# A change to a kernel

A Trainium2 kernel in raw Bass. Each change is traced through the code before it is run; then its result is given, and at the end why.

## The inputs

From the reference program:

~~~python
kernel_name = 'mk_recurrent_d1_jaxref_r8_c8ed87'
_drawn_inputs = setup_inputs
def setup_inputs(seed: int=0):
    np.random.seed(seed)
    _w = jnp.asarray
    def _L0_attn_setup():
        import jax, jax.numpy as jnp
        import numpy as np
        EMBED = 512
        H = 32
        KV = 8
        D = EMBED // H
        REP = H // KV
        def _rope(t, cos, sin):
            t = t.reshape(*t.shape[:-1], 2, D // 2)
            t1, t2 = (t[..., 0, :], t[..., 1, :])
            return jnp.concatenate([t1 * cos - t2 * sin, t1 * sin + t2 * cos], axis=-1)
        key = jax.random.key(seed)
        ks = jax.random.split(key, 7)
        B, S = (1, 256)
        x = jax.random.normal(ks[0], (B, S, EMBED), dtype=jnp.float32)
        wq = jax.random.normal(ks[1], (EMBED, EMBED), dtype=jnp.float32) * 0.02
        bq = jax.random.normal(ks[2], (EMBED,), dtype=jnp.float32) * 0.02
        wk = jax.random.normal(ks[3], (EMBED, KV * D), dtype=jnp.float32) * 0.02
        bk = jax.random.normal(ks[4], (KV * D,), dtype=jnp.float32) * 0.02
        wv = jax.random.normal(ks[5], (EMBED, KV * D), dtype=jnp.float32) * 0.02
        bv = jax.random.normal(ks[6], (KV * D,), dtype=jnp.float32) * 0.02
        return {'x': x, 'wq': wq, 'bq': bq, 'wk': wk, 'bk': bk, 'wv': wv, 'bv': bv}
    _L0_attn_in = _L0_attn_setup()
    def _L0_ffn_setup():
        import jax, jax.numpy as jnp
        import numpy as np
        C_CLAMP = 0.5
        EPS = 1e-06
        key = jax.random.key(seed)
        ks = jax.random.split(key, 6)
        B_, S, D, O, R, E = (4, 256, 512, 512, 16, 8)
        x = jax.random.normal(ks[0], (B_, S, D), dtype=jnp.float32)
        W = jax.random.normal(ks[1], (O, D), dtype=jnp.float32) * (1.0 / np.sqrt(D))
        b = jax.random.normal(ks[2], (O,), dtype=jnp.float32) * 0.01
        A = jax.random.normal(ks[3], (E, D, R), dtype=jnp.float32) * (1.0 / np.sqrt(D))
        Bm = jax.random.normal(ks[4], (E, R, O), dtype=jnp.float32) * (1.0 / np.sqrt(R))
        p_scores = jax.random.uniform(ks[5], (E,), dtype=jnp.float32)
        return {'x': x, 'W': W, 'b': b, 'A': A, 'B': Bm, 'p_scores': p_scores}
    _L0_ffn_in = _L0_ffn_setup()
    _d = {'L0_attn_x': _L0_attn_in['x'], 'L0_attn_wq': _L0_attn_in['wq'], 'L0_attn_bq': _L0_attn_in['bq'], 'L0_attn_wk': _L0_attn_in['wk'], 'L0_attn_bk': _L0_attn_in['bk'], 'L0_attn_wv': _L0_attn_in['wv'], 'L0_attn_bv': _L0_attn_in['bv'], 'L0_ffn_W': _L0_ffn_in['W'], 'L0_ffn_b': _L0_ffn_in['b'], 'L0_ffn_A': _L0_ffn_in['A'], 'L0_ffn_B': _L0_ffn_in['B'], 'L0_ffn_p_scores': _L0_ffn_in['p_scores']}
    _x0 = _d['L0_attn_x']
    _d['L0_attn_x'] = jax.random.normal(jax.random.fold_in(jax.random.key(seed), 1), (1, 1024, 512), dtype=_x0.dtype)
    del _x0
    return _d
def setup_inputs(seed=0):
    import zlib
    import numpy as np
    out = dict(_drawn_inputs(seed))
    spreads = {}
    factors = {'L0_attn_wq': 8.0,
     'L0_attn_bq': 8.0,
     'L0_attn_wk': 8.0,
     'L0_attn_bk': 8.0,
     'L0_attn_wv': 4.183,
     'L0_ffn_W': 2.852,
     'L0_ffn_b': 25.559,
     'L0_ffn_A': 5.79,
     'L0_ffn_B': 5.755,
     'L0_ffn_p_scores': 8.0,
     'L0_attn_bv': 4.493}
    for name, (base, spread) in spreads.items():
        noise = np.random.default_rng([zlib.crc32(name.encode()), seed]).standard_normal(out[name].shape)
        drawn = base * np.exp(spread * noise) if base else spread * noise
        out[name] = jnp.asarray(drawn.astype(out[name].dtype))
    for name, factor in factors.items():
        out[name] = (out[name] * factor).astype(out[name].dtype)
    return out
~~~

## The kernel

This version passes the check below. Parts that the changes do not touch are left out, as marked.

~~~python
from contextlib import ExitStack
import numpy as np
import concourse.bass as bass
from concourse import mybir
from concourse.alu_op_type import AluOpType as ALU
F32 = mybir.dt.float32
BF16 = mybir.dt.bfloat16
F32R = mybir.dt.float32r
ACT = mybir.ActivationFunctionType
AX = mybir.AxisListType
P = 128
S = 1024
E = 512
H, KV = 32, 8
D = E // H
REP = H // KV
NT = S // P
NE = E // P
HALF = S // 2
TH = NT // 2
CHUNKS = H // KV
RANK = 128
PARTS, PART_BUFS, FIRST = 2, 3, 3
Q_SLOTS = (0, 0, 1)
K_SLOTS = (0, 1, 0)
ROWS = 64
# ... lines 27 to 29 left out
VC = 32
PB = 4
# ... lines 32 to 34 left out
PJ = ([("xT", t, "act") for t in range(4)]
      + [("k", 0, "dve"), ("xT", 4, "act"), ("xT", 5, "act"), ("q", (0, 0), "dve"), ("xT", 6, "act"), ("xT", 7, "act"),
         ("k", 1, "dve"), ("q", (0, 1), "dve")]
      + [("rows of q", h, "act") for h in range(REP)]
# ... lines 39 to 48 stand in the diff
def emptied(n):
    who = PJ[n][2]
    return who, sum(w == who for _, _, w in PJ[:n + 1])
# ... lines 52 to 83 left out
LAST = KV - 1
PAIRED = (0, 2, 1, 3)
LAST_RING, LAST_MAX1 = 4, 8
BANK_C, BANK_Z, BANK_M = 2, (3, 0), 1
LAST_BANK_M = (4, "out1", 5, 6, "out0", 7, "tail")
SPLITS = {4: ((0, 1), (2,)), 5: ((3, 4), ()), 6: ((5, 6), (7, 8, 9))}
PIECE_U, PIECE_B = 2 * NE, 2 * NE + 1
PART_PAIRS = ((0, 0), (0, 1), (1, 0))
# ... lines 92 to 99 left out
def build(nc, x, wq, wk, wv, biases, bv, wT, b, A, B, p_sc, cosT, sinT, ident, identb, ones, out):
    ctx = ExitStack()
    with ctx:
        def sb(name, shape, dt=F32):
# ... lines 104 to 143 stand in the diff
        def part(n, which):
            if n < FIRST:
                return qA[:, n // 2, 2, 2 * (n % 2) + which, :]
# ... lines 147 to 161 stand in the diff
        vg = sb("vg", [P, 2, NT, VC])
        id_sb = sb("id_sb", [P, P])
        idb_sb = sb("idb_sb", [P, P], BF16)
        b_sb = sb("b_sb", [P, E])
        bv_sb = sb("bv_sb", [P, KV * D])
        bias = sb("bias", [P, CHUNKS + 1, 2])
        p_sb = sb("p_sb", [RANK, 1])
# ... lines 169 to 173 left out
        gam = sb("gam", [P, NT, 2])
# ... lines 175 to 180 left out
        sm = ctx.enter_context(nc.psum_tensor("sm", [P, 4, HALF], F32))
        st = ctx.enter_context(nc.psum_tensor("st", [P, 3, HALF], F32))
        oT = ctx.enter_context(nc.psum_tensor("oT", [P, HALF], F32))
        def last_bank(n):
            return sm[:, BANK_C, :] if n % LAST_RING == 3 else st[:, n % LAST_RING, :]
        def pj(n):
            return oT[:, :] if n % 4 == 3 else st[:, n % 4, :]
        x_in = [sem(f"x_in{t}") for t in range(NT)]
        wk_in, wq0_in, wq_in, wv_in, tab_in, ffn_in, small_in = (sem(n) for n in (
            "wk_in", "wq0_in", "wq_in", "wv_in", "tab_in", "ffn_in", "small_in"))
        id_in, ones_set = sem("id_in"), sem("ones_set")
        zeros_set, wq_put = sem("zeros_set"), sem("wq_put")
# ... lines 193 to 195 left out
        xn_done = sem("xn_done")
        pj_full, pj_act, pj_dve = sem("pj_full"), sem("pj_act"), sem("pj_dve")
        cos_mul, swapped, sin_mul = sem("cos_mul"), sem("swapped"), sem("sin_mul")
        rotated, part1, part2 = (sem(n) for n in ("rotated", "part1", "part2"))
        stacked = [sem(f"stacked{n}") for n in range(2 + 2 * CHUNKS)]
# ... lines 201 to 206 stand in the diff
        sm_full, sm_free = sem("sm_full"), sem("sm_free")
        st_full, st_free = sem("st_full"), sem("st_free")
        max_both, max_hi, max_parts, max_in = sem("max_both"), sem("max_hi"), sem("max_parts"), sem("max_in")
        v_ready, pv_done = sem("v_ready"), sem("pv_done")
        heads_out, sums_inv, heads_scaled, heads_gated, group_done = (sem(n) for n in (
            "heads_out", "sums_inv", "heads_scaled", "heads_gated", "group_done"))
        turned_out = sem("turned_out")
        dense3_full, dense3_free = sem("dense3_full"), sem("dense3_free")
        late_high, late_low = sem("late_high"), sem("late_low")
# ... lines 216 to 218 left out
        z_full, z_free, m_full, m_free = (sem(n) for n in ("z_full", "z_free", "m_full", "m_free"))
        last_gated, stored = sem("last_gated"), sem("stored")
        halves = [(kind, i) for kind, i, _ in PJ if kind in "kq"]
        def late_part(n, which):
            place, slot = 1 + n // 5, 2 * (n % 5) + which
            if slot < 2 * REP:
# ... lines 225 to 232 stand in the diff
        def dense(t):
            return z_sb[:, t, :] if t < TH else late_gate[:, t - TH, :]
        LATE = (KV - 1) * REP * D
        def load_tables(queue, odd):
# ... lines 237 to 246 left out
        def _(sp):
            for t in range(NT):
                sp.dma_start(x_sb[:, t, :], x[t * P:(t + 1) * P, :]).then_inc(x_in[t], 16)
            wq_v = wq.rearrange("(c p) n -> p c n", p=P)
# ... lines 251 to 258 stand in the diff
            sp.dma_start(B_sb[:, :], B).then_inc(ffn_in, 16)
            sp.dma_start(b_sb[:, :], b.partition_broadcast(P)).then_inc(ffn_in, 16)
# ... lines 261 to 285 left out
            for n, (kind, i) in enumerate(halves):
# ... lines 287 to 303 left out
                for slot in sorted(range(len(of_slot)), key=lambda k: of_slot[k]):
                    sp.wait_ge((part1, part2)[of_slot[slot]], n + 1)
                    for odd in range(2):
                        rows = slice(odd * ROWS + slot * D, odd * ROWS + (slot + 1) * D)
                        if kind == "k":
                            to = kA[rows, :, i * HALF:(i + 1) * HALF]
                        else:
# ... lines 311 to 323 stand in the diff
                sp.wait_ge(max_in, 16 * (2 * g + 2))
                maxima_row(g + 1, 0)
            low_maxima(0)
            sp.wait_ge(last_free, LAST_MAX1 + 1)
            sp.wait_ge(max_in, 16 * (2 * LAST + 1))
# ... lines 329 to 343 left out
        def _(pool):
            for n, v in enumerate((-0.5, 0.5, -1.0, 0.0)):
                pool.memset(consts[:, n:n + 1], v).then_inc(const_set, 1)
            pool.memset(vg[:, :, :, D + 1:VC], 0.0).then_inc(const_set, 1)
            pool.memset(vg[:, :, :, D:D + 1], 2.0).then_inc(const_set, 1)
# ... lines 349 to 356 stand in the diff
                pool.wait_ge(eps_added, t + 1)
                pool.tensor_tensor(rstd[:, t:t + 1], mv[:, t, 1:2], consts[:, 0:1], ALU.pow).then_inc(rstd_done, 1)
# ... lines 359 to 365 left out
            for slot in range(len(Q_SLOTS)):
                at = slice(slot * D, (slot + 1) * D)
                to = put_col[:, Q_SLOTS[slot], 1:, :].rearrange("p h (a r) -> p h a r", a=2)
                pool.tensor_copy(to[:, :, :, at], came).then_inc(columns_set, 1)
                for odd in range(2):
                    to = put_col[:, K_SLOTS[slot], 0, odd * ROWS:(odd + 1) * ROWS]
# ... lines 372 to 378 left out
            def low_part(n):
                pool.wait_ge(part1, n + 1)
                pool.tensor_tensor(part(n, 1), rotated_at(n), part(n, 0).bitcast(F32),
                                   ALU.subtract).then_inc(part2, 1)
            rope_sum(0)
            for n in range(len(halves) - 2):
# ... lines 385 to 390 stand in the diff
                    pool.wait_ge(diff_hi, 1)
                    pool.tensor_tensor(difference_part(1), difference, difference_part(0).bitcast(F32),
                                       ALU.subtract).then_inc(diff_lo, 1)
# ... lines 394 to 429 left out
            split(len(halves) - 2)
            gamma(1)
            split(len(halves) - 1)
            pool.wait_ge(pj_dve, emptied(PJ_AT["v", 1])[1])
# ... lines 434 to 441 stand in the diff
                pool.wait_ge(turned_out, n + 1)
                pool.tensor_tensor(sums, came[:, :, :, D], consts[:, 2:3].unsqueeze(2).broadcast_to((P, TH, REP)),
                                   ALU.pow).then_inc(sums_inv, 1)
                pool.wait_ge(sums_inv, n + 1)
                pool.tensor_tensor(to.rearrange("p t (h d) -> p t h d", h=REP), came[:, :, :, 0:D],
                                   sums.unsqueeze(3).broadcast_to((P, TH, REP, D)), ALU.mult).then_inc(heads_scaled, 1)
            def finish(g, half, n, gate_at):
                pool.wait_ge(heads_scaled, 2 * g + half + 1)
                cols = bass.ds(g * (REP * D), REP * D)
                ts = slice(half * TH, (half + 1) * TH)
                pool.tensor_tensor(gated[:, :, :], scaled[:, :, :], gate_at[:, :, cols],
                                   ALU.mult).then_inc(heads_gated, 1)
                pool.wait_ge(heads_gated, n + 1)
# ... lines 455 to 460 stand in the diff
                                   ALU.subtract).then_inc(late_low, 1)
            def step(g, first=False):
                early, later = SPLITS.get(g, ((), ()))
                if not first:
# ... lines 465 to 470 left out
                maxima(0, 2 * g + 3, 2 * g + 1,
                       (pj_full, PJ_AT["max0", 0] + 1) if first else (st_full, st_max0(g - 1) + 1))
                for n in later:
                    split_late(n)
# ... lines 475 to 480 stand in the diff
            for g in range(1, LAST):
# ... lines 482 to 489 stand in the diff
                pool.tensor_tensor(x_sb[:, t, 0:LATE], x_sb[:, t, 0:LATE], held, ALU.add).then_inc(late_added, 1)
            group_values(LAST)
# ... lines 492 to 501 left out
        def _(act):
            act.dma_start(id_sb[:, :], ident).then_inc(id_in, 16)
            act.dma_start(wk_sb[:, :, :], wk.rearrange("(c p) n -> p c n", p=P)).then_inc(wk_in, 16)
            act.dma_start(z_sb[:, :, 0:P], wq.rearrange("(c p) n -> p c n", p=P)[:, :, 0:P]).then_inc(wq0_in, 16)
            load_tables(act, 0)
            for t in range(NT):
# ... lines 508 to 513 stand in the diff
                    act.wait_ge(first_put[1], 48)
                if n >= FIRST + PART_BUFS:
                    act.wait_ge(stacked[n - PART_BUFS], 16 * SLOT_DMAS)
                act.activation(part(n, 0), rotated_at(n), ACT.Copy).then_inc(part1, 1)
            def put_k(what, i):
# ... lines 519 to 521 left out
                act.activation(k_first[rows, :], pj(e)[rows, :], ACT.Copy).then_inc(pj_act, 1)
            def put_q():
                for h in range(REP):
                    e = PJ_AT["rows of q", h]
                    act.wait_ge(pj_full, e + 1)
# ... lines 527 to 536 stand in the diff
                    act.wait_ge(sm_free, 2 * (e - 1))
                act.activation(relus[:, e % 2, :], sm[:, 2 * e % 4, :], ACT.Relu).then_inc(relu_done, 1)
            def gate_tanh_of(t):
                act.wait_ge(gate_in, t + 1)
                act.activation(m_sb[:, t % 3, :], dense(t), ACT.Tanh, scale=0.5).then_inc(gate_tanh, 1)
# ... lines 542 to 547 stand in the diff
                    act.wait_ge(norm_done, norms_in)
                act.activation(junk[:, 1, :], pj(n), ACT.Square,
                               accum_out=norms[:, t, 1:2]).then_inc(norm_done, 1)
                act.activation(m_sb[:, t % 3, :], pj(n), ACT.Copy).then_inc(pj_act, 1)
# ... lines 552 to 565 left out
            act.wait_ge(diff_done, 1)
            act.activation(difference_part(0), difference, ACT.Copy).then_inc(diff_hi, 1)
# ... lines 568 to 573 stand in the diff
                    cast(waiting)
                    waiting = None
                if (kind, i) == ("z", 2):
                    square_of_m(2, 4)
                    square_of_m(3, 5)
                for r in range(rows):
# ... lines 580 to 589 stand in the diff
                    cast(waiting)
                    waiting = None
# ... lines 592 to 608 left out
            def step(g, first=False):
                for s in range(16):
                    for h in range(REP):
# ... lines 612 to 621 left out
                        if 4 * s + h == MAX0_AT:
                            act.wait_ge(st_full, st_max0(g) + 1)
                            act.wait_ge(max_in, 16 * (2 * g + 1))
                            act.activation(maxT[:, 0, :], st[:, st_max0(0) % 3, :].bitcast(BF16)[0:32, 0:P],
                                           ACT.Copy).then_inc(st_free, 1)
                        act.wait_ge(st_full, st_score(g, s, h) + 1)
# ... lines 628 to 635 stand in the diff
                                       scale=float(D) ** -0.5).then_inc(st_free, 1)
                        if first and (s, h) == (0, 2):
# ... lines 638 to 645 stand in the diff
                            evacuate(blocks_through(g, NT - 1), 0, None if first else (sm_full, sm_out0(g - 1) + 1))
            step(0, first=True)
            for g in range(1, LAST):
                step(g)
            for s in range(2 * NT):
# ... lines 651 to 656 left out
                for k, h in enumerate(PAIRED):
                    act.wait_ge(last_full, last_score(s, k) + 1)
                    act.activation(probs[:, s % PB, h, :], last_bank(last_score(s, k)), ACT.Exp,
                                   scale=float(D) ** -0.5).then_inc(last_free, 1)
# ... lines 661 to 669 left out
        def _(dve):
# ... lines 671 to 729 left out
            def gate_sum(t):
                dve.wait_ge(gamma_done, t + 1)
                if t < TH:
                    dve.wait_ge(pj_act, emptied(PJ_AT["m", t])[1])
                dve.scalar_tensor_tensor(dense(t), m_sb[:, t % 3, :], gam[:, t, 0:1], dense(t),
                                         ALU.mult, ALU.add).then_inc(gate_in, 1)
            def gate(t):
# ... lines 737 to 744 stand in the diff
                dve.tensor_tensor(z_sb[:, t, :], pj(e), b_sb[:, :], ALU.add).then_inc(pj_dve, 1)
# ... lines 746 to 762 stand in the diff
                    add_b(i)
            def scale_heads(what, n, to, done):
                use = LAST_BANK_M.index(what)
                bank = sm[:, BANK_M, :].rearrange("p (t h c) -> p t h c", t=TH, h=REP)
# ... lines 767 to 777 left out
            def group(g, first=False):
                for j in range(64):
# ... lines 780 to 782 left out
                        both_halves(g, 0)
                    row_max(g, j, 2 if j in (OUT1_AT - 1, OUT0_AT - 1) else 1)
# ... lines 785 to 794 stand in the diff
            both_halves(LAST - 1, 1)
            def late_dense(t):
                unread = uT[:, 0:HALF]
                use = LAST_BANK_M.index(t)
                dve.wait_ge(z_full, t - TH + 1)
                dve.tensor_tensor(dense(t), sm[:, BANK_Z[t % 2], :], b_sb[:, :], ALU.add).then_inc(z_free, 1)
# ... lines 801 to 820 left out
            gate(6)
            gate_sum(7)
            gate(7)
# ... lines 824 to 831 stand in the diff
        def _(pe):
            def claim(n):
                if n >= 4:
                    who, count = emptied(n - 4)
                    pe.wait_ge(pj_act if who == "act" else pj_dve, count)
            def project(kind, i, weight, columns, moving, rows=0):
                n = PJ_AT[kind, i]
                claim(n)
                for c in range(NE):
                    mm = pe.matmul(pj(n), weight[:, c, columns], moving[:, c, :], start=(c == 0), stop=(c == NE - 1))
                    if c == NE - 1:
                        mm.then_inc(pj_full, 1)
# ... lines 844 to 849 stand in the diff
                claim(n)
                for c in range(NE):
                    mm = pe.transpose(pj(n)[:, c * P:(c + 1) * P], xn[:, t % 2, c * P:(c + 1) * P], id_sb[:, :])
                mm.then_inc(pj_full, 1)
# ... lines 854 to 859 left out
            def project_values(hh):
                n = PJ_AT["v", hh]
                claim(n)
                for t in range(TH):
                    for c in range(NE):
                        mm = pe.matmul(pj(n)[:, t * P:(t + 1) * P], xT[:, hh, c, t * P:(t + 1) * P], wv_sb[:, c, :],
                                       start=(c == 0), stop=(c == NE - 1))
                mm.then_inc(pj_full, 1)
            def put_rows(kind, i):
# ... lines 869 to 872 left out
                for which in range(PARTS):
# ... lines 874 to 876 left out
                    else:
                        of = halves.index(("k", i) if kind == "rows of k" else ("q", (0, 0)))
# ... lines 879 to 924 left out
            def next_maximum():
                e = next(entries)
                if e == 0:
                    pe.wait_ge(pj_act, emptied(PJ_AT["rows of d", 0])[1])
                if e % 16 == 0:
                    pe.wait_ge(first_put[e // 16], 48)
                if e < 16 and e % TH == 0:
                    pe.wait_ge(pj_act, emptied(PJ_AT["rows of q", e // TH])[1])
                elif e == 16:
                    pe.wait_ge(stacked[3], 16 * SLOT_DMAS)
                half, h, qt = e // 16, (e % 16) // TH, e % TH
                for kh in range(2):
                    n = 2 * e + kh
                    if n >= 4:
                        pe.wait_ge(sm_free, n - 3)
                    if kh == 0:
                        queries = qA[0:KR, half, 0, h, qt * P:(qt + 1) * P]
                    else:
                        queries = q_first[:, half, h, qt * P:(qt + 1) * P]
                    pe.matmul(sm[:, n % 4, :], queries, k_first[kh * ROWS:kh * ROWS + KR, :],
                              start=True, stop=True).then_inc(sm_full, 1)
# ... lines 946 to 972 stand in the diff
                    claim(n)
                    pe.wait_ge(max_parts, 1)
                    turn_maxima(pj(n), 0).then_inc(pj_full, 1)
            pe.wait_ge(const_set, 6)
            def dense3(part):
# ... lines 978 to 985 stand in the diff
                claim(4 + max(n for n in range(len(PJ)) if n % 4 == bank))
            for n in (0, *range(2, len(halves) - 2)):
                pe.wait_ge(stacked[n], 16 * SLOT_DMAS)
            def values(g, half, b):
# ... lines 990 to 998 left out
                for kt, first_col, end_col in block_parts(b):
                    cols = slice(first_col, end_col)
                    for h in range(REP):
                        mm = pe.matmul(oT[h * VC:(h + 1) * VC, cols], vg[:, g % 2, kt, :],
# ... lines 1003 to 1005 left out
            def turn_heads(half, bank, n_heads):
                pe.wait_ge(heads_out, n_heads)
                for t in range(TH):
                    mm = pe.transpose(bank[:, t * P:(t + 1) * P], heads[half][:, t * P:(t + 1) * P], id_sb[:, :])
# ... lines 1010 to 1187 left out
~~~

## The check

Each version is built for the chip and then run in the instruction-level simulator with its race detector on. The run must end, and the outputs must be finite and agree with the reference within bounds. A version can fail by a data race, a semaphore race, a deadlock, NaN or inf, wrong values, a read of memory that it has not written, or a refusal by the build. The simulator fills memory that was never written with NaN and refuses most reads of bytes that still belong to an earlier tile. The race detector takes semaphore waits and drains, with what follows from them, as order. Queue order serves between TensorE's matmuls and transposes, except in the row-tile case below; on another engine it does not order a compute instruction's write after an earlier compute instruction's read, whatever the distance. It also counts as data races, when nothing orders them, two engines on one PSUM bank and 32-partition quadrant, reads included; two matmuls from different row tiles of one tiling mode into one bank and quadrant; and two Pool instructions in which different Q7 cores both read or both write the same 16 partitions, the cores being counted from each operand's start partition. A wait on an engine's compute instruction covers its earlier compute instructions. Most reads of SBUF or PSUM bytes last written under another tensor's name are refused, padding included.

## Change 1, to the kernel above

~~~diff
--- before.py
+++ after.py
@@ -39,10 +39,14 @@
       + [("v", 0, "dve"), ("rows of k", 1, "act"), ("rows of d", 0, "act")])
 MIXED = [("q", (1, 0), 2), ("v", 1, 0), ("q", (1, 1), 3), ("u", 0, 3), ("q", (2, 0), 3), ("u", 1, 3), ("q", (2, 1), 3),
          ("z", 0, 3), ("q", (3, 0), 3), ("z", 1, 3), ("q", (3, 1), 3), ("z", 2, 3)]
+WT_HIGH = {("u", 0, 0): 2, ("u", 0, 1): 3, ("q", (2, 0), 0): 0, ("q", (2, 0), 1): 1}
+B_HIGH = ("u", 0, 2)
+WT_LOW = {("u", 0, 2): 2, ("u", 1, 1): 3}
+IN_PARTS = ("u", 0)
 for _kind, _i, _rows in MIXED:
     if _kind == "z":
         PJ += [("m", _i, "act")] + ([("m", _i + 1, "act")] if _i == 2 else [])
-    PJ += [(_kind, _i, "act" if _kind == "u" else "dve")]
+    PJ += [(_kind, _i, "act" if (_kind, _i) == ("u", 1) else "dve")]
     if (_kind, _i) == ("z", 1):
         PJ += [("max0", 0, "act")]
 PJ_AT = {(kind, i): n for n, (kind, i, _) in enumerate(PJ)}
@@ -104,40 +108,64 @@
             return ctx.enter_context(nc.sbuf_tensor(name, shape, dt))
         def sem(name):
             return ctx.enter_context(nc.semaphore(name))
+        with nc.sbuf_tensor("x_high_parts", [P, 2 * NE * HALF], F32R) as x_high_parts:
+            pass
         x_sb = sb("x_sb", [P, NT, E])
         n_parts = PART_BUFS * PARTS * HALF
+        wq_at = 2 * S + 4 * HALF
+        with nc.sbuf_tensor("in_front_of_wq", [P, wq_at], F32):
+            with nc.sbuf_tensor("wq_high", [P, NE, E], F32R) as wq_high:
+                pass
         arena = sb("arena", [P, n_parts + 2 * HALF * 2 + NE * E + 2 * S])
         probs = arena[:, 0:PB * REP * HALF].rearrange("p (b h n) -> p b h n", b=PB, h=REP)
         def piece(start, *shape):
             letters = "abcd"[:len(shape)]
             return arena[:, start:start + int(np.prod(shape))].rearrange(
                 f"p ({' '.join(letters)}) -> p {' '.join(letters)}", **dict(zip(letters, shape)))
-        wq_sb = piece(0, NE, E)
-        tables = piece(NE * E, 2, S)
-        rot = piece(NE * E + 2 * S, 2, HALF)
-        swp = piece(NE * E + 2 * S + 2 * HALF, 2, HALF)
+        tables = piece(0, 2, S)
+        rot = piece(2 * S, 2, HALF)
+        swp = piece(2 * S + 2 * HALF, 2, HALF)
+        wq_sb = piece(wq_at, NE, E)
         parts_at = NE * E + 2 * S + 4 * HALF
         parts = arena[:, parts_at:parts_at + n_parts].rearrange(
             "p (b k n) -> p b k n", b=PART_BUFS, k=PARTS)
         cos_sb, sin_sb = tables[:, 0, :], tables[:, 1, :]
+        with nc.sbuf_tensor("x_low_parts", [P, 2 * NE * HALF], F32R) as x_low_parts:
+            pass
         xT_sb = sb("xT_sb", [P, 2 * NE * HALF])
         xT = xT_sb[:, :].rearrange("p (h c n) -> p h c n", h=2, c=NE)
         late_heads = xT_sb[:, 0:NE * HALF].rearrange("p (t n) -> p t n", t=TH)
+        with nc.sbuf_tensor("wT_low_parts", [P, NE, E], F32R) as wT_low_parts:
+            pass
         wT_sb = sb("wT_sb", [P, NE, E])
+        with nc.sbuf_tensor("a_u_parts", [P, 2, E], F32R) as a_u_parts:
+            pass
         xn = sb("xn", [P, 2, E])
         scaled = xn[:, 0, 0:TH * REP * D].rearrange("p (t n) -> p t n", t=TH)
         with nc.sbuf_tensor("wk_sb", [P, NE, P], F32) as wk_sb:
             pass
         with nc.sbuf_tensor("k_first", [P, HALF], F32R) as k_first:
             pass
-        heads0, wv_sb = sb("heads0", [P, HALF]), sb("wv_sb", [P, NE, P])
+        heads0 = sb("heads0", [P, HALF])
+        with nc.sbuf_tensor("wT_high3", [P, E], F32R) as wT_high3:
+            pass
+        wv_sb = sb("wv_sb", [P, NE, P])
         heads = (heads0[:, :], wv_sb[:, :, :].rearrange("p c n -> p (c n)"))
         gated = xn[:, 1, 0:TH * REP * D].rearrange("p (t n) -> p t n", t=TH)
+        with nc.sbuf_tensor("a_low_parts", [P, NE, RANK], F32R) as a_low:
+            pass
         A_sb = sb("A_sb", [P, NE, RANK])
+        with nc.sbuf_tensor("b_low_parts", [RANK, E], F32R) as b_low:
+            pass
         B_sb = sb("B_sb", [RANK, E])
+        with nc.sbuf_tensor("u_high_parts", [RANK, HALF], F32R) as u_high_part:
+            pass
         uT = sb("uT", [RANK, S])
         qA = sb("qA", [P, 2, KV // 2, REP, HALF], F32R)
         kA = sb("kA", [P, KV // 2, S], F32R)
+        with nc.sbuf_tensor("in_front_of_wT", [P, TH - 1, E], F32):
+            with nc.sbuf_tensor("wT_high2", [P, E], F32R) as wT_high2:
+                pass
         z_sb = sb("z_sb", [P, TH, E])
         wq_came = z_sb[:, :, :].rearrange("p c (k d a h) -> p k a c d h", k=CHUNKS, a=2, h=REP)
         wq_rows = wq_sb.rearrange("p c (k a d h) -> p k a c d h", k=CHUNKS, a=2, h=REP)
@@ -147,15 +175,32 @@
             return parts[:, n % PART_BUFS, which, :].bitcast(F32R)
         with nc.sbuf_tensor("put_col", [P, 2 * (1 + REP) * P], F32R) as put_cols:
             put_col = put_cols[:, :].rearrange("p (k h m) -> p k h m", k=PARTS, m=P)
+        with nc.sbuf_tensor("relus", [P, 2, HALF], F32) as relus:
+            with nc.sbuf_tensor("wq_low", [P, 2, NE, P], F32R) as wq_low:
+                pass
         late_gate = sb("late_gate", [P, TH, E])
         q_first = qA[ROWS:ROWS + KR, :, LAST // 2, :, :]
+        with nc.sbuf_tensor("in_front_of_B", [P, 2, E], F32):
+            with nc.sbuf_tensor("b_high_parts", [RANK, E], F32R) as b_high:
+                pass
         m_sb = sb("m_sb", [P, 3, E])
         def rotated_at(n):
             return m_sb[:, 0, :] if n == 0 else rot[:, n % 2, :]
         difference = m_sb[:, 1, :]
         def difference_part(which):
             return qA[:, FIRST // 2, 2, 2 * (FIRST % 2) + which, :]
-        relus = x_sb[:, TH:TH + 2, :]
+        x_high = x_high_parts[:, :].rearrange("p (h c n) -> p h c n", h=2, c=NE)
+        x_low = x_low_parts[:, :].rearrange("p (h c n) -> p h c n", h=2, c=NE)
+        a_high = a_u_parts[:, 0, :].rearrange("p (c r) -> p c r", c=NE)
+        u_low = a_u_parts[:, 1, :]
+        wq_low_rows = wq_low[:, :, :, :].rearrange("p k c (a d h) -> p k a c d h", a=2, h=REP)
+        wq_high_rows = wq_high[:, :, :].rearrange("p c (k a d h) -> p k a c d h", k=CHUNKS, a=2, h=REP)
+        def wT_high(c):
+            if c < 2:
+                return wq_high[:, :, c * P:(c + 1) * P]
+            return (wT_high2, wT_high3)[c - 2][:, :].rearrange("p (c n) -> p c n", c=NE)
+        def by_columns(a):
+            return a.rearrange("p (c n) -> p c n", c=NE)
         junk = sb("junk", [P, 2, E], BF16)
         zeros = junk[:, 0, :]
         v_sb = sb("v_sb", [P, NT, KV * D])
@@ -201,6 +246,12 @@
         first_put = [sem(f"first_put{half}") for half in range(2)]
         diff_done, diff_hi, diff_lo = (sem(n) for n in ("diff_done", "diff_hi", "diff_lo"))
         relu_done = sem("relu_done")
+        a_in = sem("a_in")
+        x_high_done, x_low0_done, x_low1_done = (sem(n) for n in ("x_high_done", "x_low0_done", "x_low1_done"))
+        wq_low_done, a_high_done, a_low_done = (sem(n) for n in ("wq_low_done", "a_high_done", "a_low_done"))
+        wT_high_done, wT_low_dve, wT_low_pool = (sem(n) for n in ("wT_high_done", "wT_low_dve", "wT_low_pool"))
+        b_high_done, b_low_done, u_high_done = (sem(n) for n in ("b_high_done", "b_low_done", "u_high_done"))
+        m_scaled = sem("m_scaled")
         columns_set, idb_in, bv_in = (sem(n) for n in ("columns_set", "idb_in", "bv_in"))
         norm_done, pow_step, gamma_done = sem("norm_done"), sem("pow_step"), sem("gamma_done")
         gate_in, gate_tanh, gate_done = sem("gate_in"), sem("gate_tanh"), sem("gate_done")
@@ -225,8 +276,6 @@
                 return qA[:, slot // REP, place, slot % REP, :]
             return kA[:, place, (slot - 2 * REP) * HALF:(slot - 2 * REP + 1) * HALF]
         def late_piece(n):
-            if n < NE:
-                return xT[:, 1, n, :]
             if n < 2 * NE:
                 return wT_sb[:, n - NE, :]
             return uT[:, HALF:S] if n == PIECE_U else B_sb[:, :]
@@ -251,8 +300,8 @@
             load_tables(sp, 1)
             sp.dma_start(z_sb[:, :, P:E], wq_v[:, :, P:E]).then_inc(wq_in, 16)
             sp.dma_start(wv_sb[:, :, :], wv.rearrange("(c p) n -> p c n", p=P)).then_inc(wv_in, 16)
-            sp.dma_start(A_sb[:, :, :], A.rearrange("(c p) n -> p c n", p=P)).then_inc(ffn_in, 16)
-            sp.dma_start(p_sb[:, :], p_sc).then_inc(ffn_in, 16)
+            sp.dma_start(A_sb[:, :, :], A.rearrange("(c p) n -> p c n", p=P)).then_inc(a_in, 16)
+            sp.dma_start(p_sb[:, :], p_sc).then_inc(a_in, 16)
             sp.dma_start(idb_sb[:, :], identb).then_inc(idb_in, 16)
             sp.dma_start(bv_sb[:, :], bv.partition_broadcast(P)).then_inc(bv_in, 16)
             sp.dma_start(wT_sb[:, :, :], wT.rearrange("(c p) n -> p c n", p=P)).then_inc(ffn_in, 16)
@@ -311,13 +360,22 @@
                             to = qA[rows, i[1], i[0], :, :]
                         sp.dma_start(to.bitcast(F32), part(n, of_slot[slot])[odd * ROWS:(odd + 1) * ROWS, :].bitcast(F32)
                                      ).then_inc(stacked[n], 16)
-            sp.wait_ge(sm_free, 64)
-            for t in (TH, TH + 1):
-                sp.dma_start(x_sb[:, t, :], x[t * P:(t + 1) * P, :]).then_inc(x_in[t], 16)
+            def load_again():
+                sp.wait_ge(dense3_full, 1)
+                for t in range(TH):
+                    sp.dma_start(x_sb[:, t, :], x[t * P:(t + 1) * P, :]).then_inc(x_in[t], 16)
+                sp.dma_start(wT_sb[:, :, :], wT.rearrange("(c p) n -> p c n", p=P)).then_inc(ffn_in, 16)
+                sp.dma_start(B_sb[:, :], B).then_inc(ffn_in, 16)
             for g in range(LAST):
                 sp.wait_ge(st_free, st_max1(g) + 1)
                 sp.wait_ge(max_in, 16 * (2 * g + 1))
                 maxima_row(g, 1)
+                if g == 0:
+                    load_again()
+                if g == LAST - 1:
+                    sp.wait_ge(late_low, NE)
+                    for t in range(TH, NT):
+                        sp.dma_start(x_sb[:, t, :], x[t * P:(t + 1) * P, :]).then_inc(x_in[t], 16)
                 if g == 1:
                     low_rows()
                 sp.wait_ge(st_free, st_max0(g) + 1)
@@ -349,8 +407,13 @@
             pool.memset(kA[:, :, :].bitcast(F32), -1.0).then_inc(ones_set, 1)
             pool.wait_ge(const_set, 6)
             def put_columns(k):
+                to = wq_rows if k < 2 else wq_high_rows
                 for odd in range(2):
-                    pool.tensor_copy(wq_rows[:, k, odd], wq_came[:, k, odd]).then_inc(wq_put, 1)
+                    pool.tensor_copy(to[:, k, odd], wq_came[:, k, odd]).then_inc(wq_put, 1)
+            def low_columns(k):
+                for odd in range(2):
+                    pool.tensor_tensor(wq_low_rows[:, k - 2, odd], wq_came[:, k, odd], wq_rows[:, k, odd],
+                                       ALU.subtract).then_inc(wq_low_done, 1)
             for t in range(NT):
                 pool.wait_ge(mean_var, t + 1)
                 pool.tensor_scalar(mv[:, t, 1:2], mv[:, t, 1:2], EPS_LN, None, ALU.add).then_inc(eps_added, 1)
@@ -385,6 +448,28 @@
                 low_part(n)
                 if (halves[n]) == ("k", 1):
                     pool.tensor_tensor(difference, rotated_at(0), rotated_at(n), ALU.subtract).then_inc(diff_done, 1)
+                if halves[n] == ("q", (0, 1)):
+                    pool.wait_ge(pj_full, PJ_AT["rows of d", 0] + 1)
+                    pool.wait_ge(wq_put, 2 * CHUNKS)
+                    low_columns(2)
+                    low_columns(3)
+                if halves[n] == ("q", (1, 0)):
+                    pool.wait_ge(a_high_done, 1)
+                    pool.tensor_tensor(a_low[:, :, :], A_sb[:, :, :], a_high.bitcast(F32),
+                                       ALU.subtract).then_inc(a_low_done, 1)
+                    pool.wait_ge(x_high_done, 2)
+                    pool.wait_ge(pj_full, PJ_AT["q", (1, 1)] + 1)
+                    for c in range(NE):
+                        pool.tensor_tensor(x_low[:, 1, c, :], xT[:, 1, c, :], x_high[:, 1, c, :].bitcast(F32),
+                                           ALU.subtract).then_inc(x_low1_done, 1)
+                if halves[n] == ("q", (1, 1)):
+                    for k, c in enumerate((0, 1)):
+                        pool.wait_ge(wT_high_done, 3 + k)
+                        pool.tensor_tensor(by_columns(wT_low_parts[:, c, :]), by_columns(wT_sb[:, c, :]),
+                                           wT_high(c).bitcast(F32), ALU.subtract).then_inc(wT_low_pool, 1)
+                    pool.wait_ge(b_high_done, 1)
+                    pool.tensor_tensor(b_low[:, :], B_sb[:, :], b_high[:, :].bitcast(F32),
+                                       ALU.subtract).then_inc(b_low_done, 1)
                 if n < len(halves) - 3:
                     rope_sum(n + 1)
                 if (halves[n]) == ("k", 1):
@@ -434,8 +519,26 @@
             pool.wait_ge(bv_in, 16)
             group_values(0)
             maxima(1, 2, 64, None)
+            def first_sum(t):
+                pool.wait_ge(gamma_done, t + 1)
+                pool.wait_ge(pj_act, emptied(PJ_AT["m", t])[1])
+                pool.tensor_scalar(m_sb[:, t % 3, :], m_sb[:, t % 3, :], gam[:, t, 0:1], None,
+                                   ALU.mult).then_inc(m_scaled, 1)
+                pool.wait_ge(m_scaled, 2 * t - 1)
+                pool.tensor_tensor(z_sb[:, t, :], z_sb[:, t, :], m_sb[:, t % 3, :], ALU.add).then_inc(gate_in, 1)
+            def first_gate(t):
+                pool.wait_ge(gate_tanh, t + 1)
+                pool.tensor_scalar(m_sb[:, t % 3, :], m_sb[:, t % 3, :], 1.0, None, ALU.add).then_inc(m_scaled, 1)
+                pool.wait_ge(m_scaled, 2 * t)
+                pool.tensor_tensor(z_sb[:, t, :], z_sb[:, t, :], m_sb[:, t % 3, :], ALU.mult).then_inc(gate_done, 1)
+            first_sum(1)
             gamma(2)
+            first_gate(1)
+            first_sum(2)
             gamma(3)
+            first_gate(2)
+            first_sum(3)
+            first_gate(3)
             def scale_turned(n, to):
                 came = turned.rearrange("p (t h c) -> p t h c", t=TH, h=REP)
                 sums = rsum[:, :].rearrange("p (t h) -> p t h", t=TH)
@@ -455,6 +558,12 @@
                 pool.tensor_tensor(x_sb[:, ts, cols], x_sb[:, ts, cols], gated[:, :, :],
                                    ALU.add).then_inc(group_done, 1)
             def split_late(n):
+                if n < NE:
+                    pool.tensor_copy(late_part(n, 0), x_high[:, 1, n, :]).then_inc(late_high, 1)
+                    pool.tensor_copy(late_part(n, 1), x_low[:, 1, n, :]).then_inc(late_low, 1)
+                    return
+                if n == NE:
+                    pool.wait_ge(ffn_in, 80)
                 pool.tensor_copy(late_part(n, 0), late_piece(n)).then_inc(late_high, 1)
                 pool.wait_ge(late_high, n + 1)
                 pool.tensor_tensor(late_part(n, 1), late_piece(n), late_part(n, 0).bitcast(F32),
@@ -475,6 +584,8 @@
                 scale_turned(2 * g, scaled[:, :, :])
                 if first:
                     pool.wait_ge(gate_done, TH)
+                    for t in range(TH):
+                        pool.wait_ge(x_in[t], 32)
                 finish(g, 0, g, z_sb)
                 maxima(1, 2 * g + 4, 2 * g + 2, (st_full, st_max1(g) + 1))
             step(0, first=True)
@@ -482,8 +593,7 @@
                 step(g)
             def add_late(t):
                 pool.wait_ge(gate_done, t + 1)
-                if t in (TH, TH + 1):
-                    pool.wait_ge(x_in[t], 32)
+                pool.wait_ge(x_in[t], 32)
                 held = late_heads[:, t - TH, 0:LATE]
                 pool.tensor_tensor(held, held, late_gate[:, t - TH, 0:LATE], ALU.mult).then_inc(late_scaled, 1)
                 pool.wait_ge(late_scaled, t - TH + 1)
@@ -508,6 +618,11 @@
                 act.wait_ge(pj_full, PJ_AT["xT", t] + 1)
                 act.activation(xT[:, t // TH, :, t % TH * P:(t % TH + 1) * P],
                                pj(PJ_AT["xT", t]).rearrange("p (c n) -> p c n", c=NE), ACT.Copy).then_inc(pj_act, 1)
+                if t in (TH + 1, NT - 1):
+                    hh = t // (NT - 1)
+                    act.wait_ge(pj_act, (hh + 1) * TH)
+                    act.wait_ge(xn_done, (hh + 1) * TH)
+                    act.activation(x_high[:, hh], xT[:, hh], ACT.Copy).then_inc(x_high_done, 1)
             def cast(n):
                 act.wait_ge(rotated, n + 1)
                 if n == FIRST + PART_BUFS:
@@ -527,10 +642,10 @@
                     act.activation(qA[0:ROWS + KR, 0, 0, h, :], pj(e)[0:ROWS + KR, :], ACT.Copy).then_inc(pj_act, 1)
             def keep_u(hh):
                 e = PJ_AT["u", hh]
-                act.wait_ge(ffn_in, 80)
+                act.wait_ge(a_in, 32)
                 act.wait_ge(pj_full, e + 1)
-                act.activation(uT[:, hh * HALF:(hh + 1) * HALF], pj(e), ACT.Copy,
-                               scale=p_sb[:, 0:1]).then_inc(pj_act, 1)
+                act.activation(u_high_part[:, :] if hh == 0 else uT[:, HALF:S], pj(e), ACT.Copy,
+                               scale=p_sb[:, 0:1]).then_inc(u_high_done if hh == 0 else pj_act, 1)
             def first_relu(e):
                 act.wait_ge(sm_full, 2 * e + 1)
                 if e >= 2:
@@ -542,6 +657,8 @@
             def square_of_m(t, norms_in):
                 n = PJ_AT["m", t]
                 act.wait_ge(pj_full, n + 1)
+                if t == 2:
+                    act.wait_ge(pj_full, PJ_AT["m", TH - 1] + 1)
                 if t >= 3:
                     act.wait_ge(gate_done, t - 2)
                 if t >= 1:
@@ -568,6 +685,11 @@
             cast(3)
             put_k("rows of k", 1)
             put_k("rows of d", 0)
+            def high_of_wT(c):
+                act.wait_ge(ffn_in, 48)
+                act.wait_ge(wq_low_done, 4)
+                act.wait_ge(pj_full, PJ_AT["q", (1, 1)] + 1)
+                act.activation(wT_high(c), by_columns(wT_sb[:, c, :]), ACT.Copy).then_inc(wT_high_done, 1)
             entry, waiting = 0, None
             for kind, i, rows in MIXED:
                 if kind == "v":
@@ -580,10 +702,18 @@
                     if r == 2 and waiting is not None:
                         cast(waiting)
                         waiting = None
+                    if (kind, i, r) in WT_HIGH:
+                        high_of_wT(WT_HIGH[kind, i, r])
+                    if (kind, i, r) == B_HIGH:
+                        act.activation(b_high[:, :], B_sb[:, :], ACT.Copy).then_inc(b_high_done, 1)
                     first_relu(entry)
                     entry += 1
-                    if kind == "q" and i[0] == 3 and r == 1:
-                        gate_tanh_of(i[1])
+                    if (kind, i, r) == ("q", (1, 0), 1):
+                        act.wait_ge(a_in, 32)
+                        act.wait_ge(pj_full, PJ_AT["xT", NT - 1] + 1)
+                        act.activation(a_high, A_sb[:, :, :], ACT.Copy).then_inc(a_high_done, 1)
+                    if (kind, i, r) == ("q", (3, 0), 1):
+                        gate_tanh_of(0)
                 if kind == "q":
                     waiting = halves.index((kind, i))
                 elif waiting is not None:
@@ -628,8 +758,12 @@
                         if h == 0 and not (first and s < PB):
                             act.wait_ge(pv_done, blocks_through(g, s - PB) if s >= PB
                                         else blocks_through(g - 1, s - PB + 16))
-                        if first and h == 0 and s in (1, 2):
+                        if first and h == 0 and s == 0:
+                            act.wait_ge(sin_mul, len(halves))
+                        if first and h == 0 and s == 1:
                             act.wait_ge(part2, len(halves))
+                        if first and h == 0 and s == 2:
+                            act.wait_ge(dense3_full, 1)
                         if first and h == 0 and s == 3:
                             act.wait_ge(stacked[len(halves) - 1], 16 * SLOT_DMAS)
                         act.activation(probs[:, s % PB, h, :], st[:, st_score(0, s, h) % 3, :], ACT.Exp,
@@ -638,8 +772,8 @@
                             square_of_z(2)
                         if first and (s, h) == (2, 1):
                             square_of_z(3)
-                        if first and (s, h) in ((3, 3), (5, 3)):
-                            gate_tanh_of({3: 2, 5: 3}[s])
+                        if first and (s, h) in ((2, 3), (4, 3), (6, 3)):
+                            gate_tanh_of(s // 2)
                         if (s, h) == (1, 1) and not first:
                             evacuate(blocks_through(g - 1, 2 * NT - 1), 1, (sm_full, sm_out1(g - 1) + 1))
                         if (s, h) == (9, 1):
@@ -737,8 +871,20 @@
                 dve.wait_ge(gate_tanh, t + 1)
                 dve.scalar_tensor_tensor(dense(t), m_sb[:, t % 3, :], 1.0, dense(t),
                                          ALU.add, ALU.mult).then_inc(gate_done, 1)
-            gate_work = {("q", (3, 0), 1): (gate_sum, 0), ("z", 1, 0): (gate, 0),
-                         ("q", (3, 1), 1): (gate_sum, 1), ("z", 2, 0): (gate, 1)}
+            gate_work = {("q", (3, 0), 1): (gate_sum, 0), ("z", 1, 0): (gate, 0)}
+            def low_of_tokens():
+                dve.wait_ge(x_high_done, 1)
+                for c in range(NE):
+                    dve.tensor_tensor(x_low[:, 0, c, :], xT[:, 0, c, :], x_high[:, 0, c, :].bitcast(F32),
+                                      ALU.subtract).then_inc(x_low0_done, 1)
+            def low_of_wT(k, c):
+                dve.wait_ge(wT_high_done, k + 1)
+                dve.tensor_tensor(by_columns(wT_low_parts[:, c, :]), by_columns(wT_sb[:, c, :]),
+                                  wT_high(c).bitcast(F32), ALU.subtract).then_inc(wT_low_dve, 1)
+            def low_of_u():
+                dve.wait_ge(u_high_done, 1)
+                dve.scalar_tensor_tensor(u_low, pj(PJ_AT["u", 0]), p_sb[:, 0:1], u_high_part[:, :].bitcast(F32),
+                                         ALU.mult, ALU.subtract).then_inc(pj_dve, 1)
             def add_b(t):
                 e = PJ_AT["z", t]
                 dve.wait_ge(pj_full, e + 1)
@@ -746,17 +892,23 @@
             n = 0
             for kind, i, rows in MIXED:
                 if (kind, i) == ("z", 0):
-                    dve.wait_ge(ffn_in, 80)
+                    dve.wait_ge(ffn_in, 48)
                 for r in range(rows):
                     if (kind, i, r) == ("z", 2, 2):
                         add_b(2)
                     first_row_max(n)
                     n += 1
+                    if (kind, i, r) in WT_LOW:
+                        low_of_wT(WT_LOW[kind, i, r] - 2, WT_LOW[kind, i, r])
                     if (kind, i, r) in gate_work:
                         stage, t = gate_work[kind, i, r]
                         stage(t)
                 if kind == "q":
                     rope("q", i)
+                if (kind, i) == ("q", (1, 0)):
+                    low_of_tokens()
+                if (kind, i) == ("u", 0):
+                    low_of_u()
                 if kind == "v":
                     keep_values(i)
                 if kind == "z" and i != 2:
@@ -785,10 +937,6 @@
                     if first and j == 5:
                         dve.wait_ge(dense3_full, 1)
                         dve.tensor_tensor(z_sb[:, TH - 1, :], oT[:, :], b_sb[:, :], ALU.add).then_inc(dense3_free, 1)
-                    if first and j in (9, 17):
-                        gate_sum({9: 2, 17: 3}[j])
-                    if first and j in (21, 29):
-                        gate({21: 2, 29: 3}[j])
             group(0, first=True)
             for g in range(1, LAST):
                 group(g)
@@ -824,8 +972,8 @@
             scale_heads("tail", 2 * LAST + 1, scaled[:, :, :], LAST + 1)
             dve.tensor_tensor(scaled[:, :, :], scaled[:, :, :], late_gate[:, :, LATE:E], ALU.mult).then_inc(last_gated, 1)
             dve.wait_ge(last_gated, 1)
-            dve.wait_ge(x_in[TH], 32)
-            dve.wait_ge(x_in[TH + 1], 32)
+            for t in range(TH, NT):
+                dve.wait_ge(x_in[t], 32)
             dve.tensor_tensor(x_sb[:, TH:NT, LATE:E], x_sb[:, TH:NT, LATE:E], scaled[:, :, :],
                               ALU.add).then_inc(group_done, 1)
         @block.tensor
@@ -844,6 +992,36 @@
                     if c % 2 == 1:
                         for _ in range(max(0, min(2, rows - (c - 1)))):
                             next_maximum()
+            def project_parts(kind, i, stationary, moving, rows):
+                n = PJ_AT[kind, i]
+                claim(n)
+                for c in range(NE):
+                    for of_s, of_m in PART_PAIRS:
+                        mm = pe.matmul(pj(n), stationary(of_s, c), moving(of_m, c),
+                                       start=(c == 0 and (of_s, of_m) == PART_PAIRS[0]),
+                                       stop=(c == NE - 1 and (of_s, of_m) == PART_PAIRS[-1]))
+                    if c == NE - 1:
+                        mm.then_inc(pj_full, 1)
+                    if c % 2 == 1:
+                        for _ in range(max(0, min(2, rows - (c - 1)))):
+                            next_maximum()
+            def tokens(hh):
+                return lambda which, c: (x_high, x_low)[which][:, hh, c, :]
+            def tile_tokens(t):
+                at = slice(t % TH * P, (t % TH + 1) * P)
+                return lambda which, c: (x_high, x_low)[which][:, t // TH, c, at]
+            def wT_part(which, c):
+                return wT_high(c) if which == 0 else wT_low_parts[:, c, :]
+            def low_rank(t):
+                n = PJ_AT["m", t]
+                claim(n)
+                pe.wait_ge(pj_dve, emptied(PJ_AT["u", 0])[1])
+                pe.wait_ge(b_low_done, 1)
+                for of_u, of_b in PART_PAIRS:
+                    mm = pe.matmul(pj(n), (u_high_part[:, t * P:(t + 1) * P], u_low[:, t * P:(t + 1) * P])[of_u],
+                                   (b_high, b_low)[of_b][:, :],
+                                   start=((of_u, of_b) == PART_PAIRS[0]), stop=((of_u, of_b) == PART_PAIRS[-1]))
+                mm.then_inc(pj_full, 1)
             def turn_tokens(t):
                 n = PJ_AT["xT", t]
                 pe.wait_ge(xn_done, t + 1)
@@ -946,27 +1124,33 @@
             def turn_maxima(out_bank, half):
                 return pe.transpose(out_bank.bitcast(BF16)[0:32, 0:P], maxp[:, half, :], idb_sb[:, :])
             for kind, i, rows in MIXED:
-                if kind == "q":
+                if kind == "q" and i[0] == 1:
                     c, hh = i
                     project("q", i, wq_sb, slice(c * P, (c + 1) * P), xT[:, hh], rows)
                 if kind == "v":
                     project_values(i)
                 if (kind, i) == ("u", 0):
-                    pe.wait_ge(ffn_in, 80)
+                    pe.wait_ge(x_high_done, 2)
+                    pe.wait_ge(x_low0_done, NE)
+                    pe.wait_ge(a_low_done, 1)
+                if (kind, i) == ("u", 1):
+                    pe.wait_ge(x_low1_done, NE)
+                if (kind, i) == ("q", (2, 0)):
+                    pe.wait_ge(wq_low_done, 4)
+                if (kind, i) == ("z", 0):
+                    pe.wait_ge(wT_low_dve, 2)
+                    pe.wait_ge(wT_low_pool, 2)
+                if kind == "q" and i[0] > 1:
+                    k, hh = i
+                    project_parts("q", i, lambda which, c: wq_high[:, c, k * P:(k + 1) * P] if which == 0
+                                  else wq_low[:, k - 2, c, :], tokens(hh), rows)
                 if kind == "u":
-                    project("u", i, A_sb, slice(0, RANK), xT[:, i], rows)
+                    project_parts("u", i, lambda which, c: (a_high, a_low)[which][:, c, :], tokens(i), rows)
                 if kind == "z":
-                    dense_tile = xT[:, i // TH, :, i % TH * P:(i % TH + 1) * P]
-                    n = PJ_AT["m", i]
-                    claim(n)
-                    pe.wait_ge(pj_act, emptied(PJ_AT["u", i // TH])[1])
-                    pe.matmul(pj(n), uT[:, i * P:(i + 1) * P], B_sb[:, :], start=True, stop=True).then_inc(pj_full, 1)
+                    low_rank(i)
                     if i == 2:
-                        n = PJ_AT["m", TH - 1]
-                        claim(n)
-                        pe.matmul(pj(n), uT[:, (TH - 1) * P:TH * P], B_sb[:, :],
-                                  start=True, stop=True).then_inc(pj_full, 1)
-                    project("z", i, dense_tile, slice(0, P), wT_sb, rows)
+                        low_rank(TH - 1)
+                    project_parts("z", i, tile_tokens(i), wT_part, rows)
                 if (kind, i) == ("z", 1):
                     pe.wait_ge(idb_in, 16)
                     n = PJ_AT["max0", 0]
@@ -978,8 +1162,10 @@
                 if part == 0:
                     claim_bank(3)
                 for c in (2 * part, 2 * part + 1):
-                    mm = pe.matmul(oT[:, :], xT[:, 0, c, (TH - 1) * P:TH * P], wT_sb[:, c, :],
-                                   start=(c == 0), stop=(c == NE - 1))
+                    for of_x, of_w in PART_PAIRS:
+                        mm = pe.matmul(oT[:, :], tile_tokens(TH - 1)(of_x, c), wT_part(of_w, c),
+                                       start=(c == 0 and (of_x, of_w) == PART_PAIRS[0]),
+                                       stop=(c == NE - 1 and (of_x, of_w) == PART_PAIRS[-1]))
                 if part == 1:
                     mm.then_inc(dense3_full, 1)
             def claim_bank(bank):
~~~

### Trace

1. Hunks in order.
- Constants `WT_HIGH`, `B_HIGH`, `WT_LOW`, `IN_PARTS`; `("u",0)` is now emptied by dve.
- Allocation: opened-and-closed F32R tensors alias the next `sb`: `x_high_parts` on `x_sb[:,0:4]`, `wq_high` at `wq_at` in `arena`, `x_low_parts` on `xT_sb`, `wT_low_parts` on `wT_sb`, `a_u_parts` on `xn`, `wT_high3` on `wv_sb`, `a_low` on `A_sb`, `b_low` on `B_sb`, `u_high_part` on `uT[:,0:512]`, `wT_high2` on `z_sb[:,3]`, `relus` and `wq_low` on `late_gate`, `b_high` on `m_sb[:,2]`. `tables`, `rot`, `swp`, `wq_sb` reordered.
- New semaphores; `late_piece` loses `n < NE`.
- SP: `A`, `p` move to `a_in`; `load_again`; reload of x tiles 4..7.
- Pool: `put_columns`, `low_columns`, low parts, `first_sum`/`first_gate`, `split_late`, `x_in` waits.
- ACT: `x_high`, `keep_u`, `high_of_wT`, `b_high`, `a_high`, waits at s = 0..3, tanh times.
- DVE: low parts; gate work for t = 1..3 removed.
- PE: `project_parts`, `low_rank`, `dense3` in parts.

2. PJ indices: xT0..3 = 0..3, k0 4, q00 7, xT7 9, k1 10, q01 11, rows of q 12..15. The lines before `("v",0)` end there, so v0 16, rows of k 17, rows of d 18, q10 19, v1 20, q11 21, u0 22, q20 23, u1 24, q21 25, m0 26, z0 27, q30 28, m1 29, z1 30, max0 31, q31 32, m2 33, m3 34, z2 35.

3. Arena. `wq_at` = 2048+2048 = 4096; `wq_sb` 4096..6144; `parts_at` = 6144. `probs` slot 0 covers tables (wait `sin_mul`), slot 1 rot/swp (`part2`), slot 2 wq (`dense3_full`, after the last `wT_high(0/1)` read), slot 3 parts (`stacked`). All four match. The closed tensors are no larger than what follows them: `relus` 1024 + `wq_low` 1024 = 2048 = `late_gate`.

4. Names. Is every F32R name written before it is read? `low_columns` reads `wq_rows[:, k, odd]` for k = 2, 3. `put_columns` now writes those chunks `to = wq_rows if k < 2 else wq_high_rows`. `wq_rows` is a view of `wq_sb = piece(wq_at, NE, E)`, so of the tensor `arena`. `wq_high_rows` is a view of the separate tensor `wq_high`, at the same bytes. So columns 256..511 of each c are last written under the name `wq_high` and then read under `arena`:
`pool.tensor_tensor(wq_low_rows[:, k - 2, odd], wq_came[:, k, odd], wq_rows[:, k, odd], ALU.subtract)`.
The other subtractions read the high part through its own name: `a_high.bitcast(F32)`, `x_high[...].bitcast(F32)`, `wT_high(c).bitcast(F32)`, `b_high[:, :].bitcast(F32)`. This one does not. No printed line writes `arena[4096+256..]` after `put_columns(2)`; before the change `wq_rows` was the only writer there. The calls to `put_columns` are in lines left out, but `pool.wait_ge(wq_put, 2 * CHUNKS)` = 8 needs all four chunks. The check refuses most reads of bytes last written under another tensor's name. This read is such a read, on every schedule, at Pool's step `("q",(0,1))`, after `pj_full` 19.

5. Is anything met before that point? ACT's `x_high[:, 0]` copy at t = 5 (`hh = 5 // 7 = 0`): waits `pj_act` 4 (xT tiles 0..3 written) and `xn_done` 4. It overwrites `x_sb[:,0:4]` only; 4096 elements are both halves: `x_high_parts` is [P, 2·4·512] = 4096 floats, and `x_sb` is 8·512 = 4096. Correction to step 1: it covers all of `x_sb`, half hh on tiles 4hh..4hh+3. Readers of those tiles are the statistics and `xn`; `xn_done` follows `rstd`, which follows `mean_var`. At t = 7: `pj_act` 8, `xn_done` 8. The eight xT entries are the first eight act increments. Both copies are ordered.

6. `wq_low` write over `late_gate`/`put_col` bytes: `put_col` is 1280 floats and overlaps `wq_low` at 1024..1280; `pj_full` 19 follows the last `put_rows` matmul. `relus` at 0..1024 over `put_col`: `first_relu` waits `sm_full`, whose matmuls are later on PE. `wq_came` lies in `z_sb`, written by DMA; Pool read it earlier after its waits. These close, so the same instruction fails only on its second input.

7. `a_high` on `xn[:,0]`: waits `pj_full` 10, the last transposes. `a_low` over `A_sb` in place, after `a_high_done`. `A_sb` is read under its own name, then rewritten. Elementwise aliasing at one address, ordered by that wait.

8. `x_low` over `xT`. Half 1: Pool waits `pj_full` 22 (q11, v1 done), safe. Half 0: `low_of_tokens` runs after `rope("q",(1,0))`, which needs `pj_full` 20; readers of `xT[:,0]` are k0, q00, v0, q10 (entry 19), all covered. ACT's read is covered by `x_high_done` 1.

9. `high_of_wT`: `ffn_in` now has wT, B, b = 48; `load_again` adds 32 = 80, gated by `dense3_full`, which follows the waiters at 48. `wT_high2` on `z_sb[:,3]` after `wq_low_done` 4. `wT_high3` on `wv_sb` after `pj_full` 22, past v1. `wT_high(0/1)` are chunks 0, 1 of wq, last read by q11. Order 2, 3, 0, 1 gives counts 1..4: DVE waits 1, 2; Pool waits 3, 4. Counts agree. `b_high` on `m_sb[:,2]` follows the `ffn_in` wait on ACT.

10. u0 bank (`pj(22)`): ACT copies, DVE reads after `u_high_done`, so no two engines at once; `claim(26)` waits the dve count. `u_low` on `xn[:,1]`, free after entry 9. `b_high` is overwritten by `square_of_m(2)`, which waits `pj_full` 35 (m3 done).

11. `m_scaled`: first_sum(1) makes 1 and waits 1; first_gate(1) 2, waits 2; up to 5 and 6 for t = 3. `gate_in`: DVE gives 1, Pool 2..4 after `gamma_done`; whether Pool's increment is ordered after ACT's wait for 1 goes through `pj_act` of m1, partly in lines left out. `first_sum` has no printed wait for `add_b(t)`; `gamma` needs the z norm, in lines left out. `first_sum(3)` needs `square_of_z(3)` at s = 2, tanh 3 at (6,3): no printed cycle.

12. Reloads: `load_again` overwrites `x_sb[0:4]` after `dense3_full`; wT and B likewise, read once `split_late(4)` has waited for `ffn_in` 80. Tiles 4..7 after `late_low` 4; the `late_low` copies follow the `x_high` copies on Pool and cover them. `late_heads` lies on `xT_sb` half 0, written later.

13. Weighing. No printed operand is illegal: Pool touches no PSUM, `low_of_u` has one PSUM input. The certain fault is step 4: `low_columns(2)` reads `wq_rows` of `arena`, whose bytes were last written as `wq_high`. It comes early, before the open questions of step 11. Numerically the bytes would hold the right value, so the failure expected is the refusal of a read under another tensor's name.

Verdict before the run: it reads memory that it has not written, or goes out of bounds (chance of passing: 14 in 100).

### Result

The version read memory that it had not written, or went out of bounds.

~~~text
RuntimeError: Attempt to read data for sbuf tensor arena (id: 10) accessed memory that's potentially conflicting with
  - wq_high (line 117, 
~~~

## Trying a fix

Step 4 found it: the message's reading tensor `arena` (id 10) is `wq_rows` in `low_columns`; the conflicting `wq_high`, line 117, is where `put_columns` now writes. The message is cut there. Read `wq_high_rows` as F32; the other printed subtractions already use the written name.

~~~diff
--- before.py
+++ after.py
@@ -413,5 +413,6 @@
             def low_columns(k):
                 for odd in range(2):
-                    pool.tensor_tensor(wq_low_rows[:, k - 2, odd], wq_came[:, k, odd], wq_rows[:, k, odd],
+                    pool.tensor_tensor(wq_low_rows[:, k - 2, odd], wq_came[:, k, odd],
+                                       wq_high_rows[:, k, odd].bitcast(F32),
                                        ALU.subtract).then_inc(wq_low_done, 1)
             for t in range(NT):
~~~

The subtraction now reads the same bytes under the name that wrote them, after `wq_put` has reached 8, so this refusal should go. No count, address or value changes. The remaining risk is a fault that the early stop hid: the step 0 waits of ACT against `first_sum` and `first_gate`, the reloads, or another aliased tensor in left-out lines. The printed waits show no cycle, so a pass is more likely than not. Chance of passing: 69 in 100.

The patched version passed the check.

The pass confirms that the refused read was the third operand of `low_columns` and that no further fault trips the simulator; the patched version was not run on a chip. The patch reads the same bytes at the same moment under the other name, so the program does what it did and only the check falls quiet. It gives up no overlap and no part of the change, and the printed lines show no second place to mend.

## Why change 1 failed

The check states the deciding rule: most reads of bytes last written under another tensor's name are refused. Before the change `put_columns` wrote every chunk through `wq_rows`, so writer and reader used one name. The two views have the same offsets and rearrangement, and the wait for `wq_put` already ordered the read. Only the checker objects; a chip would read the same bytes (not run).

The trace in hindsight. Step 4 decided it by comparing the name written with the name read. Its remark that no printed line writes those bytes of `arena` after `put_columns(2)` is too wide: slot 2 of `probs` lies there by step 3, but its writes come after the refused read. The next clause, that before the change `wq_rows` was the only writer there, is false: `wq_sb` then began at 0 of `arena`, where slot 0 of `probs` was written too, and the bytes from 4096 on belonged to `rot` and `swp`. Step 1 is false in "`x_high_parts` on `x_sb[:,0:4]`": the tensor covers all eight tiles, as step 5 corrected. It also lists `relus` among the F32R tensors, but `relus` is F32. The patched version differs from the failing one only in that operand, so the doubts of step 11 (`gate_in` order, no printed wait for `add_b(t)`) trip no check in the simulator. Steps 4 (the calls of `put_columns`), 5 (the chain behind `xn_done`), 6 (the body of `put_rows` and the waits for `wq_came`), 8 (the wait inside `rope`) and 11 rested on left-out lines.

To carry over. When a change lays a tensor of another name, of whatever type, over an existing buffer and redirects a write to the new name, list every later read of those bytes and check that it uses the name that wrote them last, with a bitcast if needed.
